# A change to a kernel

A Trainium2 kernel in raw Bass. Each change is traced through the code before it is run; then its result is given, and at the end why.

## The inputs

From the reference program:

~~~python
kernel_name = 'mk_prb_d1_jaxref_r2_24aaca'
_drawn_inputs = setup_inputs
def setup_inputs(seed: int=0):
    np.random.seed(seed)
    _w = jnp.asarray
    def _L0_attn_setup():
        import jax, jax.numpy as jnp
        import numpy as np
        EMB = 512
        HEADS = 16
        HEAD_DIM = EMB // HEADS
        key = jax.random.key(seed)
        ks = jax.random.split(key, 5)
        B, N = (2, 1024)
        x = jax.random.normal(ks[0], (B, N, EMB), dtype=jnp.float32)
        lim_qkv = 1.0 / np.sqrt(EMB)
        qkv_w = jax.random.uniform(ks[1], (3 * EMB, EMB), minval=-lim_qkv, maxval=lim_qkv, dtype=jnp.float32)
        qkv_b = jax.random.uniform(ks[2], (3 * EMB,), minval=-lim_qkv, maxval=lim_qkv, dtype=jnp.float32)
        proj_w = jax.random.uniform(ks[3], (EMB, EMB), minval=-lim_qkv, maxval=lim_qkv, dtype=jnp.float32)
        proj_b = jax.random.uniform(ks[4], (EMB,), minval=-lim_qkv, maxval=lim_qkv, dtype=jnp.float32)
        return {'x': x, 'qkv_w': qkv_w, 'qkv_b': qkv_b, 'proj_w': proj_w, 'proj_b': proj_b}
    _L0_attn_in = _L0_attn_setup()
    def _L0_ffn_setup():
        import jax, jax.numpy as jnp
        import numpy as np
        TOP_K = 2
        key = jax.random.key(seed)
        ks = jax.random.split(key, 6)
        B, S, D, E = (8, 2048, 512, 8)
        s = 1.0 / np.sqrt(D)
        return {'x': jax.random.normal(ks[0], (B, S, D), dtype=jnp.float32), 'Wr': jax.random.normal(ks[1], (D, E), dtype=jnp.float32) * s, 'br': jnp.zeros((E,), dtype=jnp.float32), 'W1': jax.random.normal(ks[2], (E, D, D), dtype=jnp.float32) * s, 'b1': jnp.zeros((E, D), dtype=jnp.float32), 'W2': jax.random.normal(ks[3], (E, D, D), dtype=jnp.float32) * s, 'b2': jnp.zeros((E, D), dtype=jnp.float32)}
    _L0_ffn_in = _L0_ffn_setup()
    _d = {'L0_attn_x': _L0_attn_in['x'], 'L0_attn_qkv_w': _L0_attn_in['qkv_w'], 'L0_attn_qkv_b': _L0_attn_in['qkv_b'], 'L0_attn_proj_w': _L0_attn_in['proj_w'], 'L0_attn_proj_b': _L0_attn_in['proj_b'], 'L0_ffn_Wr': _L0_ffn_in['Wr'], 'L0_ffn_br': _L0_ffn_in['br'], 'L0_ffn_W1': _L0_ffn_in['W1'], 'L0_ffn_b1': _L0_ffn_in['b1'], 'L0_ffn_W2': _L0_ffn_in['W2'], 'L0_ffn_b2': _L0_ffn_in['b2']}
    _x0 = _d['L0_attn_x']
    _d['L0_attn_x'] = jax.random.normal(jax.random.fold_in(jax.random.key(seed), 1), (4, 2048, 512), dtype=_x0.dtype)
    del _x0
    return _d
def setup_inputs(seed=0):
    import zlib
    import numpy as np
    out = dict(_drawn_inputs(seed))
    spreads = {'L0_ffn_br': (0.0, 0.1), 'L0_ffn_b1': (0.0, 0.1), 'L0_ffn_b2': (0.0, 0.1)}
    factors = {'L0_attn_qkv_w': 3.531, 'L0_attn_qkv_b': 4.175, 'L0_attn_proj_b': 3.037}
    for name, (base, spread) in spreads.items():
        noise = np.random.default_rng([zlib.crc32(name.encode()), seed]).standard_normal(out[name].shape)
        drawn = base * np.exp(spread * noise) if base else spread * noise
        out[name] = jnp.asarray(drawn.astype(out[name].dtype))
    for name, factor in factors.items():
        out[name] = (out[name] * factor).astype(out[name].dtype)
    return out
~~~

## The kernel

This version passes the check below. Parts that the changes do not touch are left out, as marked.

~~~python
import concourse.bass as bass
from concourse import mybir
from collections import namedtuple
from contextlib import ExitStack
F32 = mybir.dt.float32
F32R = mybir.dt.float32r
U32 = mybir.dt.uint32
ALU = mybir.AluOpType
ACT = mybir.ActivationFunctionType
AX = mybir.AxisListType
P = 128
B, N, C = 4, 2048, 512
H, D = 16, 32
E = 8
EPS = 1e-5
SCALE = float(D) ** -0.5
CC = C // P
TOK = 512
NCH = N // TOK
TT = TOK // P
HQ = H // 4
NQ = B * HQ
KT = N // P
def since(base, count):
    return max(base + count, 0) if isinstance(base, int) else base + count
Front = namedtuple("Front", "at space ident ident_ok ones unit_max row_max shift head_ld q_ld unit_ready bank_read max_done rows_ready "
                            "shift_done shift_ld ones_ok")
def next_place(nc):
    return -(-nc.sbuf_base // 32) * 32
def front_keys(front):
    return front.space[0:3 * D + 1, 0:4 * N].rearrange("p (h n) -> p h n", n=N)
def front_queries(front, qc):
    at = 4 * N + qc * 4 * TOK
    return front.space[0:3 * D + 1, at:at + 4 * TOK].rearrange("p (h n) -> p h n", n=TOK)
def dense_stage(nc, front, x, x0, wqkvT, qk_bT, v_b, wr, br, w1, b1T, w2, b2, proj_b, qh_d, ql_d, kh_d, kl_d, v_d, y_d):
    NW = 3 * C
    WP = 2 * C
    ORDER = ["qk"] * 8 + ["v"] * 4 + ["h", "h", "t"] * 4
    PER = {k: ORDER.count(k) for k in ("qk", "v", "h", "t")}
    ctx = ExitStack()
    with ctx:
        def sb(name, shape, dt):
            return ctx.enter_context(nc.sbuf_tensor(name, shape, dt))
        def sem(name):
            return ctx.enter_context(nc.semaphore(name))
        wq_flat = [front.space[:, i * CC * NW:(i + 1) * CC * NW] for i in range(2)]
        wq_hi, wq_lo = (w.rearrange("p (c n) -> p c n", n=NW) for w in wq_flat)
# ... lines 48 to 54 stand in the diff
        h_hi = sb("h_hi", [P, 2, TOK], F32R)
        h_lo = sb("h_lo", [P, 2, TOK], F32R)
        qk_hi = sb("qk_hi", [P, 2, TOK], F32R)
        qk_lo = sb("qk_lo", [P, 2, TOK], F32R)
        v_out = sb("v_out", [P, 2, C], F32)
        y_out = sb("y_out", [P, 2, C], F32)
        x_res = sb("x_res", [P, 2, C], F32)
        v_bias = sb("v_bias", [P, C], F32)
        p_bias = sb("p_bias", [P, C], F32)
        y_bias = sb("y_bias", [P, C], F32)
        qk_bias = sb("qk_bias", [P, 8], F32)
        b1_sb = sb("b1_sb", [P, 2, CC], F32)
        ident, ident_ok = front.ident, front.ident_ok
# ... lines 68 to 77 left out
        br_sb = sb("br_sb", [B, E], F32)
        score = sb("score", [B, E], F32)
        top = sb("top", [B, E], F32)
        top_i = sb("top_i", [B, E], U32)
# ... lines 82 to 87 stand in the diff
        stage_ld = [sem(f"stage_ld{i}") for i in range(2)]
        flat_ld = [sem(f"flat_ld{i}") for i in range(3)]
        w_hi_done, w_lo_done = sem("w_hi_done"), sem("w_lo_done")
        x_ld = [sem(f"x_ld{i}") for i in range(TT)]
        ln_step, var_summed, var_ready, rstd_done, ln_done = sem("ln_step"), sem("var_summed"), sem("var_ready"), sem("rstd_done"), sem("ln_done")
        ready = {k: sem(f"{k}_ready") for k in ("qk", "v", "h", "t")}
        t_hi, t_lo = sem("t_hi"), sem("t_lo")
        qk_hi_done, qk_lo_done = sem("qk_hi_done"), sem("qk_lo_done")
        v_done, gelu_done, h_hi_done, h_lo_done, h_used = (
            sem(n) for n in ("v_done", "gelu_done", "h_hi_done", "h_lo_done", "h_used"))
        emptied = {"qk": qk_lo_done, "v": v_done, "h": gelu_done, "t": t_lo}
        o_ready, y_added, y_done = sem("o_ready"), sem("y_added"), sem("y_done")
        qk_st = [sem(f"qk_st{i}") for i in range(2)]
        v_st = [sem(f"v_st{i}") for i in range(2)]
        y_st = [sem(f"y_st{i}") for i in range(2)]
        res_ld = [sem(f"res_ld{i}") for i in range(2)]
        b1_ld, bias_half, bias_done = sem("b1_ld"), sem("bias_half"), sem("bias_done")
        NPRE = CC * NW // WP
        NEXP = 2 * 2 * CC * C // WP
# ... lines 107 to 129 left out
                return o_ready, b * NCH * TT + i * TT
            return h_used, since(b * NCH * 7, i * 7 + max(j - 1, 0))
        def bank_of_t(n):
            return n if n < TT else (8 + 4 + 3 * (n % TT) + 2) % 4
# ... lines 134 to 144 stand in the diff
                sp.dma_start(x0_sb, x0).then_inc(x0_ld, 16)
                for t in range(TT):
                    sp.dma_start(xt[:, t, :], x[t * P:(t + 1) * P, :]).then_inc(x_ld[t], 16)
                sp.dma_start(wr_sb[:, :, :], wr.rearrange("(c p) e -> p c e", p=P)).then_inc(const_ld, 16)
# ... lines 149 to 159 left out
                for t in range(TT):
                    sp.wait_ge(ready["t"], t + 1)
                    sp.dma_start(xt[:, t, :], x[TOK + t * P:TOK + (t + 1) * P, :]).then_inc(x_ld[t], 16)
# ... lines 163 to 165 left out
                def load_piece(b, pick, m):
                    e, mat, c2 = m // 4, m // 2 % 2, m % 2
                    sp.wait_ge(w_lo_done, b * NEXP + NPRE + m - 1)
                    src = (w1, w2)[mat][bass.ds(pick[e], 1), c2 * 2 * P:(c2 + 1) * 2 * P, :]
                    sp.dma_start(stage[:, m % 2, :].rearrange("p (c n) -> p c n", n=C),
# ... lines 171 to 176 stand in the diff
                        sp.wait_ge(qk_st[i], B * NCH * 4 * 32)
                    for qc in range(2):
# ... lines 179 to 185 stand in the diff
                def turn(b, last):
                    def load_first_bias(pick):
                        sp.wait_ge(gelu_done, b * NCH * PER["h"])
                        for e in range(2):
                            sp.dma_start(b1_sb[:, e, :], b1T[bass.ds(pick[e], 1), :, :].rearrange("a p c -> (a p) c")).then_inc(b1_ld, 16)
                    def load_second_bias(pick):
                        sp.wait_ge(y_added, b * NCH * TT)
                        for e in range(2):
# ... lines 194 to 199 stand in the diff
                            sp.wait_ge(qk_lo_done, b * NCH * 8 + i * 8 + m + 1)
                            sp.dma_start(hi_d[bass.ds(b * HQ + m % 4, 1), :, dst].rearrange("a p n -> (a p) n"),
                                         qk_hi[:, m % 2, :].bitcast(F32)).then_inc(qk_st[m % 2], 16)
                            sp.dma_start(lo_d[bass.ds(b * HQ + m % 4, 1), :, dst].rearrange("a p n -> (a p) n"),
                                         qk_lo[:, m % 2, :].bitcast(F32)).then_inc(qk_st[m % 2], 16)
# ... lines 205 to 211 left out
                        for t in range(TT):
                            sp.wait_ge(v_done, b * NCH * TT + i * TT + t + 1)
# ... lines 214 to 223 left out
                        if not (last and i >= NCH - 2):
                            for t in range(TT):
                                sp.wait_ge(ready["t"], b * NCH * TT + i * TT + TT + t + 1)
                                sp.dma_start(xt[:, t, :], x[bass.ds(tok + 2 * TOK + t * P, P), :]).then_inc(x_ld[t], 16)
# ... lines 228 to 236 left out
                        for t in range(TT):
                            if i == 0 and t < 2:
                                sp.wait_ge(bias_half, b + 1)
                            else:
                                sp.wait_ge(y_added, b * NCH * TT + i * TT + t - 1)
# ... lines 242 to 251 left out
                sp.dma_start(front_queries(front, 0)[3 * D:3 * D + 1, :, :].bitcast(F32), front.shift[:, :].bitcast(F32)).then_inc(front.shift_ld, 16)
                for i in range(2):
                    sp.wait_ge(qk_st[i], B * NCH * 4 * 32)
# ... lines 255 to 257 left out
            def _(pool):
                pool.memset(ident[:, :], 0.0).then_inc(zeroed, 1)
                pool.wait_ge(zeroed, 1)
                pool.affine_select(out=ident[:, :], in_=ident[:, :], compare_op=ALU.not_equal, fill=1.0, base=0,
                                   pattern=[[-1, P]], channel_multiplier=1).then_inc(ident_ok, 1)
                def inverse_deviation(rows, cols, count):
                    pool.wait_ge(var_ready, count)
                    pool.tensor_tensor(rstd[0:rows, 0:cols], var_eps[0:rows, 0:cols], minus_half[0:rows, 0:cols],
# ... lines 266 to 271 left out
                def turn(b, last):
                    for i in range(NCH):
                        if not (last and i == NCH - 1):
                            inverse_deviation(P, TT, b * NCH + i + 3)
                        for j in range(8):
# ... lines 277 to 281 left out
                            if last and i == NCH - 1 and 2 <= j < 6:
                                pool.wait_ge(ready["v"], B * NCH * TT)
                                pool.wait_ge(h_lo_done, b * NCH * 8 + n + 1)
                                pool.memset(front_keys(front)[3 * D:3 * D + 1, j - 2, :].bitcast(F32), 1.0).then_inc(front.ones_ok, 1)
                                pool.wait_ge(front.ones_ok, j)
                        for t in range(TT):
# ... lines 288 to 290 left out
                            pool.wait_ge(y_added, b * NCH * TT + n + 1)
# ... lines 292 to 295 left out
            def _(act):
                def transposed_hi(b, n, s, t):
                    act.wait_ge(ready["t"], b * NCH * TT + n + 1)
                    act.activation(xnT_hi[:, s, :, t * P:(t + 1) * P],
                                   rot[bank_of_t(n)][:, :].rearrange("p (c n) -> p c n", n=P), ACT.Copy).then_inc(t_hi, 1)
                def expert(b, m):
                    act.wait_ge(stage_ld[m % 2], 16 * (2 if m % 2 else 1) + 16 * (NEXP // 2 * b + m // 2 + 1))
                    if not is_first(b):
                        if m < 2:
                            act.wait_ge(ready["h"], b * NCH * 8 - 4)
                        elif m < 4:
                            act.wait_ge(h_used, b * NCH * 7 - 3)
                        elif m < 6:
                            act.wait_ge(ready["h"], b * NCH * 8)
# ... lines 310 to 313 left out
                for k in range(NPRE):
# ... lines 315 to 318 left out
                    act.activation(wq_hi[:, :, k * PW:(k + 1) * PW], pre_place[k], ACT.Copy).then_inc(w_hi_done, 1)
                def turn(b, last):
                    for i in range(NCH):
                        for m in range(8):
                            n = i * 8 + m
                            act.wait_ge(ready["qk"], b * NCH * 8 + n + 1)
                            if n == 0:
                                act.wait_ge(const_ld, 80)
                            act.wait_ge(qk_st[m % 2], since(b * NCH * 4 * 32, (n // 2) * 32))
                            act.activation(qk_hi[:, m % 2, :], rot[m % 4][:, :], ACT.Identity,
# ... lines 329 to 333 left out
                        for j in range(8):
# ... lines 335 to 337 left out
                            act.wait_ge(ready["h"], b * NCH * 8 + n + 1)
                            act.wait_ge(h_lo_done, since(b * NCH * 8, n - 1))
                            act.activation(h_f[:, j % 2, :], rot[bank_of_h(j, last and i == NCH - 1)][:, :], ACT.Gelu,
                                           bias=b1_sb[:, j // 4, j % 4:j % 4 + 1]).then_inc(gelu_done, 1)
# ... lines 342 to 351 left out
                act.wait_ge(front.rows_ready, 1)
                act.activation(front.shift[:, :], rot[0][0:4 * TT, 0:P], ACT.Copy, scale=-1.0).then_inc(front.shift_done, 1)
            @block.vector
            def _(dve):
                dve.wait_ge(x0_ld, 16)
                def combine(rows, cols, stepped, count):
                    r, c = slice(0, rows), slice(0, cols)
# ... lines 359 to 363 left out
                    dve.scalar_tensor_tensor(out=mean_gap[r, c], in0=mean_gap[r, c], scalar=C / 4.0, in1=mean_gap[r, c],
# ... lines 365 to 369 left out
                    dve.tensor_scalar(var_eps[r, c], var_eps[r, c], 1.0 / C, EPS, ALU.mult, ALU.add).then_inc(var_ready, 1)
# ... lines 371 to 384 left out
                def transposed_lo(b, n, s, t):
                    dve.wait_ge(t_hi, b * NCH * TT + n + 1)
                    dst = slice(t * P, (t + 1) * P)
                    dve.tensor_tensor(xnT_lo[:, s, :, dst], rot[bank_of_t(n)][:, :].rearrange("p (c n) -> p c n", n=P),
                                      xnT_hi[:, s, :, dst].bitcast(F32), ALU.subtract).then_inc(t_lo, 1)
# ... lines 390 to 396 stand in the diff
                                             scalar=0.5 if m // 2 % 2 else 1.0,
                                             in1=we_flat[0][:, m * WP:(m + 1) * WP].bitcast(F32),
                                             op0=ALU.mult, op1=ALU.subtract).then_inc(w_lo_done, 1)
# ... lines 400 to 407 left out
                dve.tensor_copy(x0T[:, :, :], rot[0][:, 0:CC * B].rearrange("p (c b) -> p c b", b=B)).then_inc(x0_sbd, 1)
                for t in range(TT):
                    norm_apply(0, 0, t)
                for k in range(NPRE):
# ... lines 412 to 415 left out
                    dve.tensor_tensor(wq_lo[:, :, k * PW:(k + 1) * PW], pre_place[k],
                                      wq_hi[:, :, k * PW:(k + 1) * PW].bitcast(F32), ALU.subtract).then_inc(w_lo_done, 1)
                    if k == 2:
                        dve.wait_ge(x0_sc, 1)
                        dve.wait_ge(const_ld, 80)
                        dve.tensor_tensor(score[:, :], acc[0][0:B, 0:E], br_sb[:, :], ALU.add).then_inc(x0_step, 1)
# ... lines 422 to 433 left out
                def turn(b, last):
                    for i in range(NCH):
                        for m in range(8):
                            n = i * 8 + m
                            dve.wait_ge(qk_hi_done, b * NCH * 8 + n + 1)
                            dve.wait_ge(qk_st[m % 2], since(b * NCH * 4 * 32, (n // 2) * 32))
                            dve.scalar_tensor_tensor(out=qk_lo[:, m % 2, :], in0=rot[m % 4][:, :], scalar=qk_bias[:, m:m + 1],
                                                     in1=qk_hi[:, m % 2, :].bitcast(F32), op0=ALU.add,
                                                     op1=ALU.subtract).then_inc(qk_lo_done, 1)
                            if i == 0 and is_first(b) and m in FIRST_M:
# ... lines 444 to 449 stand in the diff
                                elif m == 5:
                                    norm_combine(b, i + 1)
                                elif m >= 6:
                                    norm_apply(b, i + 1, 2 * (m - 6))
                                    norm_apply(b, i + 1, 2 * (m - 6) + 1)
                        for t in range(TT):
                            n = i * TT + t
# ... lines 457 to 462 stand in the diff
                            if end:
                                units(first_unit(j), UNITS[j][0])
                            dve.wait_ge(gelu_done, b * NCH * 8 + n + 1)
                            dve.wait_ge(*used_hidden(b, i, j))
# ... lines 467 to 472 stand in the diff
                                expert_lo(b, FIRST_J[j])
                            if i == 0 and not is_first(b) and j in LATE_J:
                                expert_lo(b, LATE_J[j])
# ... lines 476 to 479 left out
                        for t in range(TT):
                            n = i * TT + t
                            dve.wait_ge(o_ready, b * NCH * TT + n + 1)
                            dve.wait_ge(res_ld[t % 2], b * (NCH * TT // 2 + 1) * 16 + (n // 2 + 2) * 16)
# ... lines 484 to 495 stand in the diff
            def _(pe):
                pe.wait_ge(ident_ok, 1)
                pe.wait_ge(x0_norm, 1)
                for c in range(CC):
                    last_op = pe.transpose(rot[0][:, c * B:(c + 1) * B], x0_sb[:, c * P:(c + 1) * P], ident[0:B, 0:B])
                last_op.then_inc(x0_tr, 1)
                pe.wait_ge(x0_sbd, 1)
                def transpose_tile(b, n, t):
                    pe.wait_ge(ln_done, b * NCH * TT + n + 1)
                    for c in range(CC):
                        op = pe.transpose(rot[bank_of_t(n)][:, c * P:(c + 1) * P], xt[:, t, c * P:(c + 1) * P], ident[:, :])
                    op.then_inc(ready["t"], 1)
                def split_product(out, pairs, start, stop):
                    for k, ((lh, ll), (rh, rl)) in enumerate(pairs):
                        pe.matmul(out, lh, rh, start=start and k == 0, stop=False)
                        pe.matmul(out, lh, rl, start=False, stop=False)
                        op = pe.matmul(out, ll, rh, start=False, stop=stop and k == len(pairs) - 1)
                    return op
                for t in range(TT):
                    transpose_tile(0, t, t)
                pe.wait_ge(const_ld, 80)
                for c in range(CC):
                    last_op = pe.matmul(acc[0][0:B, 0:E], x0T[:, c, :], wr_sb[:, c, :], start=(c == 0), stop=(c == CC - 1))
# ... lines 519 to 534 stand in the diff
                        if j < 8:
                            if j < 2:
                                pe.wait_ge(v_done, B * NCH * TT - 3 + j)
                            else:
                                pe.wait_ge(gelu_done, B * NCH * 8 - 8 + j - 1)
                            e, cols = j // 4, slice(j % 4 * P, (j % 4 + 1) * P)
# ... lines 541 to 557 stand in the diff
                                                   k == 0, k == 7)
                                if k == 7:
                                    op.then_inc(o_ready, 1)
                                elif t == TT - 1:
# ... lines 562 to 574 stand in the diff
                        pe.wait_ge(t_hi, b * NCH * TT + (i + 1) * TT)
                        pe.wait_ge(t_lo, b * NCH * TT + (i + 1) * TT)
                        u = 0
                        for m in range(8):
                            if i == 0 and is_first(b):
                                pe.wait_ge(w_lo_done, m * P // PW + 1)
# ... lines 581 to 596 stand in the diff
                            continue
                        for j in range(9):
                            if j < 8:
                                if i == 0:
                                    pe.wait_ge(w_lo_done, b * NEXP + NPRE + j // 4 * 4 + 2)
                                pe.wait_ge(*used_bank(b, i, u, last))
                                e, cols = j // 4, slice(j % 4 * P, (j % 4 + 1) * P)
                                split_product(rot[u % 4][:, :], [((we_hi[:, e, 0, c, cols], we_lo[:, e, 0, c, cols]), (xnT_hi[:, s, c, :], xnT_lo[:, s, c, :]))
                                                                 for c in range(CC)], True, True).then_inc(ready["h"], 1)
# ... lines 606 to 611 left out
                            if j > 0:
# ... lines 613 to 617 left out
                                for t in range(TT):
                                    if k == 0 and i == 0 and is_first(b):
                                        pe.wait_ge(x0_step, 1)
                                    if k == 0:
                                        pe.wait_ge(y_added, since(b * NCH * TT, i * TT + t + 1 - TT))
                                    rows = slice(t * P, (t + 1) * P)
                                    op = split_product(acc[t][:, :], [((h_hi[:, k % 2, rows], h_lo[:, k % 2, rows]),
# ... lines 625 to 632 left out
def attention_stage(nc, front, qh_d, ql_d, kh_d, kl_d, v_d, inv_d, o_d, proj_wT, y_d, out):
    R = 3 * D
    QC = N // TOK
    UN = 4 * TT * (N // 512)
    NP = KT // 2
    QR = 4 * TOK // P
# ... lines 639 to 651 left out
    with ctx:
        def sb(name, shape, dt):
            return ctx.enter_context(nc.sbuf_tensor(name, shape, dt))
        def sem(name):
            return ctx.enter_context(nc.semaphore(name))
        keys1_at = next_place(nc)
        keys1 = sb("k_x1", [P, 4, N], F32R)
        queries_at = next_place(nc)
        queries = [sb(f"q_x{i}", [P, 4, TOK], F32R) for i in range(2, QC)]
        k_x = [front_keys(front), keys1[0:R + 1, :, :]]
        q_x = [front_queries(front, i) for i in range(2)] + [q[0:R + 1, :, :] for q in queries]
        v_sb = [sb(f"v_sb{i}", [P, KT, P], F32) for i in range(2)]
        p_sb = sb("p_sb", [P, SLOTS, 4, TOK], F32)
        p_pair = sb("p_pair", [P, 4, 4, TOK], F32)
        ident, ones, unit_max, row_max, shift = front.ident, front.ones, front.unit_max, front.row_max, front.shift
        o_raw = sb("o_raw", [P, TOK], F32)
        sum_raw = sb("sum_raw", [P, TOK], F32)
        o_inv = sb("o_inv", [P, TOK], F32)
        sum_t = sb("sum_t", [P, QR], F32)
        inv_t = sb("inv_t", [P, QR], F32)
        st_ps = [ctx.enter_context(nc.psum_tensor(f"st_ps{i}", [P, TOK], F32)) for i in range(SB)]
        mx_ps = [ctx.enter_context(nc.psum_tensor(f"mx_ps{i}", [P, 512], F32)) for i in range(RING)]
        o_ps = ctx.enter_context(nc.psum_tensor("o_ps", [P, TOK], F32))
        def old_keys(piece):
            return front.space[:, piece * CC * TOK:(piece + 1) * CC * TOK].rearrange("p (c n) -> p c n", n=TOK)
        def unrounded(name, at):
            return nc.alloc_sbuf_tensor_at(name, [P, CC, TOK], F32, offset=at)[:, :, :]
        piece = CC * TOK * 4
# ... lines 680 to 688 left out
        w_ld, w_hi_done, w_lo_done = sem("w_ld"), sem("w_hi_done_c"), sem("w_lo_done_c")
        first_ld, first_hi, last_joined = sem("first_ld"), sem("first_hi"), sem("last_joined")
        o_ld = [sem(f"o_ld{i}") for i in range(NCH)]
        y_ld = [sem(f"y_ld{i}") for i in range(NCH)]
        out_st = [sem(f"out_st{i}") for i in range(NCH)]
        hi_done, lo_done, prod_done, out_added = sem("hi_done"), sem("lo_done"), sem("prod_done"), sem("out_added")
        k_ld = [sem(f"k_ld{i}") for i in range(2)]
        q_ld = front.q_ld
        v_ld = [sem(f"v_ld{i}") for i in range(2)]
        shift_ld, o_st = front.shift_ld, sem("o_st")
        ones_ok, unit_ready, bank_read, max_done = front.ones_ok, front.unit_ready, front.bank_read, front.max_done
        st_ready, rows_ready = sem("st_ready"), front.rows_ready
        pv_done, sum_done = sem("pv_done"), sem("sum_done")
        exp_done, o_copied, shift_done = sem("exp_done"), sem("o_copied"), front.shift_done
        inv_done, o_done = sem("inv_done"), sem("o_done")
        pair_done, joined = sem("pair_done"), sem("joined")
        sum_ld, inv_st, inv_ld = sem("sum_ld"), sem("inv_st"), sem("inv_ld")
# ... lines 706 to 710 left out
        FIRST = sum(s.count("U") for s in STEPS[AHEAD:])
        PARTS_AT = [at for _, _, _, at in PARTS]
        FILLS = [(j, i, step) for j in range(NP) for i, step in enumerate(STEPS[j]) if step in "UTZ"]
        PLACE = {(j, i): p for p, (j, i, _) in enumerate(FILLS)}
        PLACES = -(-len(FILLS) // RING) * RING
        TURNED = [p for p, (_, _, step) in enumerate(FILLS) if step == "T"][0]
        UNIT_PLACE = [p for p, (j, _, step) in enumerate(FILLS) if step == "U" and j >= AHEAD]
# ... lines 718 to 759 left out
        with nc.Block() as block:
            @block.sync
            def _(sp):
                def load_keys(it, u, h, part):
                    sp.dma_start(k_x[u][part * D:(part + 1) * D, h, :].bitcast(F32),
                                 (kh_d, kh_d, kl_d)[part][it, h * D:(h + 1) * D, :]).then_inc(k_ld[u], 16)
# ... lines 766 to 768 left out
                def load_query_part(it, qc, part):
                    src = (qh_d, ql_d, qh_d)[part]
                    sp.dma_start(q_x[qc][part * D:(part + 1) * D, :, :].bitcast(F32),
                                 src[it, :, qc * TOK:(qc + 1) * TOK].rearrange("(h d) n -> d h n", d=D)).then_inc(q_ld[qc], 16)
# ... lines 773 to 779 left out
                def spread_sums(read):
                    sp.wait_ge(bank_read, read)
                    sp.dma_start(sum_t[:, :], sum_raw[0:P:D, :]).then_inc(sum_ld, 16)
# ... lines 783 to 785 left out
                def spread_inverse(count):
# ... lines 787 to 789 left out
                    for h in range(4):
                        sp.dma_start(o_inv[h * D:(h + 1) * D, :], inv_d[h, :].partition_broadcast(D)).then_inc(inv_ld, 16)
# ... lines 792 to 800 left out
                def turn(L, first, last):
                    for g in range(G):
                        u, qc = g // QC, g % QC
# ... lines 804 to 817 left out
                        def load_out(part, score):
                            sp.wait_ge(st_ready, L * G * SK + g * SK + score)
                            rows = slice(part * P, (part + 1) * P)
                            if qc == 0:
                                sp.dma_start(w_f[:, part, :], proj_wT[rows, :]).then_inc(w_ld, 16)
                            elif qc == 1:
                                sp.dma_start(o_first[:, part, :], o_d[part, :, 0:TOK]).then_inc(first_ld, 16)
                            elif qc == 2:
                                sp.wait_ge(pv_done, (L * G + QC) * KT)
                                sp.dma_start(y_in[0][:, part, :], y_d[rows, :]).then_inc(y_ld[0], 16)
                            else:
                                sp.dma_start(o_in[1][:, part, :], o_d[part, :, TOK:2 * TOK]).then_inc(o_ld[1], 16)
# ... lines 830 to 850 left out
                def load_o(b, i):
                    sp.dma_start(o_in[i], o_d[bass.ds(b * HQ, HQ), :, i * TOK:(i + 1) * TOK].rearrange("q p n -> p q n")).then_inc(o_ld[i], 16)
                def load_y(b, i):
                    sp.dma_start(y_in[i], y_d[bass.ds(b * N + i * TOK, TOK), :].rearrange("(t p) n -> p t n", p=P)).then_inc(y_ld[i], 16)
                def store_out(b, i):
                    sp.wait_ge(out_added, b * NCH * TT + (i + 1) * TT)
                    sp.dma_start(out[bass.ds(b * N + i * TOK, TOK), :].rearrange("(t p) n -> p t n", p=P), y_in[i]).then_inc(out_st[i], 16)
# ... lines 858 to 955 left out
            def _(act):
                def turn_shift(count):
                    act.wait_ge(rows_ready, count)
# ... lines 959 to 1007 left out
            def _(dve):
                def unit(base, n):
                    dve.wait_ge(unit_ready, base + n + 1)
                    dve.reduce_max(unit_max[:, n // 4, n % 4:n % 4 + 1], mx_ps[UNIT_PLACE[n] % RING][:, :], AX.X).then_inc(bank_read, 1)
                def rows(count, read):
                    dve.wait_ge(bank_read, read)
                    dve.wait_ge(rows_ready, count - 1)
                    dve.reduce_max(row_max[:, :], unit_max[:, :, :], AX.X).then_inc(max_done, 1)
                def gather(groups, at, place, read):
                    dve.wait_ge(sum_done, groups * NS + PARTS_BY[at])
                    if at == PARTS_AT[0]:
                        if not (isinstance(groups, int) and groups == 0):
                            dve.wait_ge(sum_ld, groups * 16)
                        dve.tensor_copy(sum_raw[:, :], mx_ps[place % RING][:, :]).then_inc(bank_read, 1)
                    else:
                        dve.wait_ge(bank_read, read)
                        dve.tensor_tensor(sum_raw[:, :], mx_ps[place % RING][:, :], sum_raw[:, :], ALU.add).then_inc(bank_read, 1)
# ... lines 1025 to 1091 left out
                def turn(L, first, last):
                    for g in range(G):
                        for j in range(NP):
# ... lines 1095 to 1100 left out
                            units = 0
                            for i, step in enumerate(STEPS[j]):
                                if step == "U":
                                    n, units = unit_at(j, i), units + 1
                                    if not (last and g + ahead >= G):
                                        if n == 0:
                                            dve.wait_ge(max_done, L * G + g + 2)
# ... lines 1108 to 1150 left out
            def _(pe):
                def emptied(L, g, place, first, last):
                    if place - RING == TURNED:
                        pe.wait_ge(shift_done, L * G + g + 2)
                    elif not (first and reads(g, place - RING, first, last) == 0):
                        pe.wait_ge(bank_read, read_count(L, g, place - RING, first, last))
                def unit(n, u, qc):
                    h, t, kc = n // (4 * TT), n // 4 % TT, n % 4
                    pe.matmul(mx_ps[UNIT_PLACE[n] % RING][:, :], q_x[qc][0:R, h, t * P:(t + 1) * P], k_x[u][0:R, h, kc * 512:(kc + 1) * 512],
                              start=True, stop=True).then_inc(unit_ready, 1)
# ... lines 1161 to 1163 left out
                def values(L, n, u, kt):
                    pe.wait_ge(exp_done, L * G * SK + 4 * n + 4)
                    for h in range(4):
                        rows = slice(h * D, (h + 1) * D)
# ... lines 1168 to 1182 left out
                def out_product(i, t, n, bank):
                    c, rows = n // 3, slice(t * P, (t + 1) * P)
# ... lines 1185 to 1206 left out
                def turn(L, first, last):
                    for g in range(G):
                        u, qc = g // QC, g % QC
# ... lines 1210 to 1288 left out
def block_kernel(nc, x, qkv_wT, qk_bT, v_b, proj_wT, proj_b, wr, br, w1, b1T, w2, b2, out):
    def scratch(name, shape):
        return nc.dram_tensor(name, shape, F32, kind="Internal").ap()
    qh_d, ql_d, kh_d, kl_d, o_d = (scratch(n, (NQ, P, N)) for n in ("q_hi_d", "q_lo_d", "k_hi_d", "k_lo_d", "o_d"))
# ... lines 1293 to 1298 left out
    with ctx:
        front = Front(at=next_place(nc),
                      space=ctx.enter_context(nc.sbuf_tensor("front", [P, 4 * N + 2 * 4 * TOK], F32R)),
                      ident=ctx.enter_context(nc.sbuf_tensor("ident", [P, P], F32)),
                      ident_ok=ctx.enter_context(nc.semaphore("ident_ok")),
                      unit_max=ctx.enter_context(nc.sbuf_tensor("unit_max", [P, 4 * TT, N // 512], F32)),
                      row_max=ctx.enter_context(nc.sbuf_tensor("row_max", [P, 4 * TT], F32)),
                      ones=ctx.enter_context(nc.sbuf_tensor("ones", [P, D], F32)),
                      shift=ctx.enter_context(nc.sbuf_tensor("shift", [4 * TT, P], F32R)),
                      rows_ready=ctx.enter_context(nc.semaphore("rows_ready")),
                      shift_done=ctx.enter_context(nc.semaphore("shift_done")),
                      shift_ld=ctx.enter_context(nc.semaphore("shift_ld")),
                      head_ld=[ctx.enter_context(nc.semaphore(f"head_ld{i}")) for i in range(4)],
                      q_ld=[ctx.enter_context(nc.semaphore(f"q_ld{i}")) for i in range(N // TOK)],
                      unit_ready=ctx.enter_context(nc.semaphore("unit_ready")),
                      bank_read=ctx.enter_context(nc.semaphore("bank_read")),
                      max_done=ctx.enter_context(nc.semaphore("max_done")),
                      ones_ok=ctx.enter_context(nc.semaphore("ones_ok")))
# ... lines 1317 to 1345 left out
~~~

## The check

Each version is built for the chip and then run in the instruction-level simulator with its race detector on. The run must end, and the outputs must be finite and agree with the reference within bounds. A version can fail by a data race, a semaphore race, a deadlock, NaN or inf, wrong values, a read of memory that it has not written, or a refusal by the build. The simulator fills memory that was never written with NaN and refuses most reads of bytes that still belong to an earlier tile. The race detector takes semaphore waits and drains, with what follows from them, as order. Queue order serves between TensorE's matmuls and transposes, except in the row-tile case below; on another engine it does not order a compute instruction's write after an earlier compute instruction's read, whatever the distance. It also counts as data races, when nothing orders them, two engines on one PSUM bank and 32-partition quadrant, reads included; two matmuls from different row tiles of one tiling mode into one bank and quadrant; and two Pool instructions in which different Q7 cores both read or both write the same 16 partitions, the cores being counted from each operand's start partition. A wait on an engine's compute instruction covers its earlier compute instructions. Most reads of SBUF or PSUM bytes last written under another tensor's name are refused, padding included.

## Change 1, to the kernel above

~~~diff
--- before.py
+++ after.py
@@ -48,7 +48,9 @@
         we_hi = sb("we_hi", [P, 2, 2, CC, C], F32R)
         we_lo = sb("we_lo", [P, 2, 2, CC, C], F32R)
         stage = sb("stage", [P, 2, WP], F32)
+        xt_at = next_place(nc)
         xt = sb("xt", [P, TT, C], F32)
+        old_xt = nc.alloc_sbuf_tensor_at("old_xt", [P, N], F32R, offset=xt_at)
         xnT_hi = sb("xnT_hi", [P, 2, CC, TOK], F32R)
         xnT_lo = sb("xnT_lo", [P, 2, CC, TOK], F32R)
         h_f = sb("h_f", [P, 2, TOK], F32)
@@ -82,6 +84,7 @@
         top_row = sb("top_row", [1, B * E], U32)
         rot = [ctx.enter_context(nc.psum_tensor(f"rot{i}", [P, 512], F32)) for i in range(4)]
         acc = [ctx.enter_context(nc.psum_tensor(f"acc{i}", [P, 512], F32)) for i in range(TT)]
+        early_ld = [sem(f"early_ld{i}") for i in range(3)]
         const_ld, x0_ld, row_ld, zeroed = (sem(n) for n in ("const_ld", "x0_ld", "row_ld", "zeroed"))
         x0_norm, x0_tr, x0_sbd, x0_sc, x0_step, x0_top = (
             sem(n) for n in ("x0_norm", "x0_tr", "x0_sbd", "x0_sc", "x0_step", "x0_top"))
@@ -134,11 +137,21 @@
         def bank_of_h(j, end):
             return j % 2 if end else (8 + 4 + 3 * (j // 2) + j % 2) % 4
         UN = 4 * TT * (N // 512)
-        UNITS = [(0, 0)] * 3 + [(4, 8)] * 5 + [(0, 4)]
+        EARLY_HEADS = 2
+        EARLY_UNITS = EARLY_HEADS * UN // 4
+        UNITS_OF = [0] * 2 + [4] * 6 + [2] * 4
         AHEAD_UNITS = 16
-        assert sum(sum(u) for u in UNITS) == UN
+        UNITS = [(0, 0)] * 3 + [(2, 6)] * 5 + [(0, 8)]
+        TURN_AT = 8
+        assert sum(UNITS_OF) == EARLY_UNITS and sum(sum(u) for u in UNITS) == UN - EARLY_UNITS + AHEAD_UNITS
         def first_unit(j):
-            return sum(sum(u) for u in UNITS[:j])
+            return EARLY_UNITS + sum(sum(u) for u in UNITS[:j])
+        def unit_bank(n):
+            return acc[n % 4] if n < EARLY_UNITS else rot[2 + n % 2]
+        assert first_unit(TURN_AT - 1) == UN
+        free = NCH % 2
+        early_q = xnT_lo[0:3 * D, free, :, :]
+        early_k = [xnT_hi[0:3 * D, free, :, :].rearrange("p c n -> p (c n)"), old_xt[0:3 * D, :]]
         with nc.Block() as block:
             @block.sync
             def _(sp):
@@ -171,6 +184,17 @@
                                  src.rearrange("a (c p) n -> (a p) c n", p=P)).then_inc(stage_ld[m % 2], 16)
                 for m in range(2):
                     load_piece(0, picked(0), m)
+                def load_early():
+                    for i in range(2):
+                        sp.wait_ge(qk_st[i], NCH * 4 * 32)
+                    sp.wait_ge(ready["h"], B * NCH * 8 - 8)
+                    sp.wait_ge(ready["t"], B * NCH * TT)
+                    for part, src in enumerate((qh_d, ql_d, qh_d)):
+                        sp.dma_start(early_q[part * D:(part + 1) * D, :, :].bitcast(F32),
+                                     src[0, :, 0:TOK].rearrange("(h d) n -> d h n", d=D)).then_inc(early_ld[2], 16)
+                    for h in range(EARLY_HEADS):
+                        for part, src in enumerate((kh_d, kh_d, kl_d)):
+                            sp.dma_start(early_k[h][part * D:(part + 1) * D, :].bitcast(F32), src[0, h * D:(h + 1) * D, :]).then_inc(early_ld[h], 16)
                 def load_front():
                     sp.wait_ge(ready["v"], B * NCH * TT)
                     for i in range(2):
@@ -179,7 +203,7 @@
                         for part, src in enumerate((qh_d, ql_d, qh_d)):
                             sp.dma_start(front_queries(front, qc)[part * D:(part + 1) * D, :, :].bitcast(F32),
                                          src[0, :, qc * TOK:(qc + 1) * TOK].rearrange("(h d) n -> d h n", d=D)).then_inc(front.q_ld[qc], 16)
-                        for h in range(2 * qc, 2 * qc + 2):
+                        for h in range(EARLY_HEADS * (1 - qc), EARLY_HEADS * (1 - qc) + 2):
                             for part, src in enumerate((kh_d, kh_d, kl_d)):
                                 sp.dma_start(front_keys(front)[part * D:(part + 1) * D, h, :].bitcast(F32),
                                              src[0, h * D:(h + 1) * D, :]).then_inc(front.head_ld[h], 16)
@@ -194,6 +218,8 @@
                             sp.dma_start(x_res[:, e, :], b2[bass.ds(pick[e], 1), :].rearrange("a n -> (a n)").partition_broadcast(P)).then_inc(res_ld[e], 16)
                     for i in range(NCH):
                         tok = b * N + i * TOK
+                        if last and i == NCH - 1:
+                            load_early()
                         for m in range(8):
                             hi_d, lo_d = ((qh_d, ql_d), (kh_d, kl_d))[m // 4]
                             dst = slice(i * TOK, (i + 1) * TOK)
@@ -390,7 +416,7 @@
                 def units(start, count):
                     for n in range(start, start + count):
                         dve.wait_ge(front.unit_ready, n + 1)
-                        dve.reduce_max(front.unit_max[:, n % UN // 4, n % 4:n % 4 + 1], rot[2 + n % 2][:, :], AX.X).then_inc(front.bank_read, 1)
+                        dve.reduce_max(front.unit_max[:, n % UN // 4, n % 4:n % 4 + 1], unit_bank(n)[:, :], AX.X).then_inc(front.bank_read, 1)
                 def expert_lo(b, m):
                     dve.wait_ge(w_hi_done, NEXP * b + NPRE + m + 1)
                     dve.scalar_tensor_tensor(out=we_flat[1][:, m * WP:(m + 1) * WP], in0=stage[:, m % 2, :],
@@ -444,6 +470,8 @@
                                 expert_lo(b, FIRST_M[m])
                             if i == 0 and not is_first(b) and m in LATE_M:
                                 expert_lo(b, LATE_M[m])
+                            if last and i == NCH - 1:
+                                units(sum(UNITS_OF[:m]), UNITS_OF[m])
                             if not (last and i == NCH - 1):
                                 if 1 <= m < 5:
                                     norm_stats(b, i + 1, m - 1)
@@ -457,6 +485,8 @@
                             dve.wait_ge(ready["v"], b * NCH * TT + n + 1)
                             dve.wait_ge(v_st[t % 2], since(b * NCH * TT // 2 * 16, (n // 2) * 16))
                             dve.tensor_tensor(v_out[:, t % 2, :], rot[t % 4][:, :], v_bias[:, :], ALU.add).then_inc(v_done, 1)
+                            if last and i == NCH - 1:
+                                units(sum(UNITS_OF[:8 + t]), UNITS_OF[8 + t])
                         end = last and i == NCH - 1
                         for j in range(8):
                             n = i * 8 + j
@@ -467,6 +497,10 @@
                             dve.tensor_copy(h_hi[:, j % 2, :], h_f[:, j % 2, :]).then_inc(h_hi_done, 1)
                             if end:
                                 units(first_unit(j) + UNITS[j][0], UNITS[j][1])
+                            if end and j == TURN_AT - 2:
+                                dve.wait_ge(front.bank_read, UN)
+                                dve.reduce_max(front.row_max[:, :], front.unit_max[:, :, :], AX.X).then_inc(front.max_done, 1)
+                                dve.wait_ge(front.max_done, 1)
                             if j % 2 and not (last and i == NCH - 1):
                                 transposed_lo(b, i * TT + TT + j // 2, (i + 1) % 2, j // 2)
                             if i == 0 and is_first(b) and j in FIRST_J:
@@ -484,12 +518,7 @@
                             dve.wait_ge(y_st[t % 2], since(b * NCH * TT // 2 * 16, (n // 2) * 16))
                             dve.tensor_tensor(y_out[:, t % 2, :], acc[t][:, :], x_res[:, t % 2, :], ALU.add).then_inc(y_added, 1)
                             if end:
-                                units(first_unit(8) + t, 1)
-                        if end:
-                            dve.wait_ge(front.bank_read, UN)
-                            dve.reduce_max(front.row_max[:, :], front.unit_max[:, :, :], AX.X).then_inc(front.max_done, 1)
-                            dve.wait_ge(front.max_done, 1)
-                            units(UN, AHEAD_UNITS)
+                                units(first_unit(8) + UNITS[8][1] // TT * t, UNITS[8][1] // TT)
                 for b in range(B):
                     turn(b, b == B - 1)
             @block.tensor
@@ -519,16 +548,35 @@
                 last_op.then_inc(x0_sc, 1)
                 def unit(n):
                     qc, h, t, kc = n // UN, n % UN // (4 * TT), n // 4 % TT, n % 4
-                    if n % UN == 0:
+                    early = n < EARLY_UNITS
+                    if n == 0:
+                        pe.wait_ge(early_ld[2], 48)
+                    if n == EARLY_UNITS or n == UN:
                         pe.wait_ge(front.q_ld[qc], 48)
                     if n % (4 * TT) == 0:
-                        pe.wait_ge(front.head_ld[h], 48)
-                    if n < 2:
-                        pe.wait_ge(v_done, B * NCH * TT - 1 + n)
+                        pe.wait_ge(early_ld[h] if early else front.head_ld[h], 48)
+                    if n < 4:
+                        pe.wait_ge(y_added, B * NCH * TT - 2 * TT + n + 1)
+                    elif early:
+                        pe.wait_ge(front.bank_read, n - 3)
+                    elif n < EARLY_UNITS + 2:
+                        pe.wait_ge(v_done, B * NCH * TT - 1 + n - EARLY_UNITS)
                     else:
                         pe.wait_ge(front.bank_read, n - 1)
-                    pe.matmul(rot[2 + n % 2][:, :], front_queries(front, qc)[0:3 * D, h, t * P:(t + 1) * P],
-                              front_keys(front)[0:3 * D, h, kc * 512:(kc + 1) * 512], start=True, stop=True).then_inc(front.unit_ready, 1)
+                    queries = early_q if early else front_queries(front, qc)
+                    keys = early_k[h] if early else front_keys(front)[0:3 * D, h, :]
+                    pe.matmul(unit_bank(n)[:, :], queries[0:3 * D, h, t * P:(t + 1) * P], keys[:, kc * 512:(kc + 1) * 512],
+                              start=True, stop=True).then_inc(front.unit_ready, 1)
+                def with_units(out, pairs, u):
+                    n = sum(UNITS_OF[:u])
+                    for c in range(CC):
+                        op = split_product(out, pairs[c:c + 1], c == 0, c == CC - 1)
+                        if c < CC - 1:
+                            for k in range(UNITS_OF[u] * c // CC, UNITS_OF[u] * (c + 1) // CC):
+                                unit(n + k)
+                    for k in range(UNITS_OF[u] * (CC - 1) // CC, UNITS_OF[u]):
+                        unit(n + k)
+                    return op
                 def last_hidden(s):
                     for j in range(9):
                         n = first_unit(j)
@@ -541,17 +589,21 @@
                             for c in range(CC):
                                 op = split_product(rot[bank_of_h(j, True)][:, :], [((we_hi[:, e, 0, c, cols], we_lo[:, e, 0, c, cols]),
                                                                                     (xnT_hi[:, s, c, :], xnT_lo[:, s, c, :]))], c == 0, c == CC - 1)
-                                if UNITS[j][0]:
-                                    unit(n + c)
+                                for k in range(UNITS[j][0] * c // CC, UNITS[j][0] * (c + 1) // CC):
+                                    unit(n + k)
                             op.then_inc(ready["h"], 1)
                         n += UNITS[j][0]
                         if j > 0:
                             k = j - 1
                             pe.wait_ge(h_hi_done, B * NCH * 8 - 8 + k + 1)
                             pe.wait_ge(h_lo_done, B * NCH * 8 - 8 + k + 1)
+                            if j == TURN_AT:
+                                pe.wait_ge(front.max_done, 1)
+                                pe.wait_ge(gelu_done, B * NCH * 8 - 1)
+                                pe.transpose(rot[0][0:4 * TT, 0:P], front.row_max[:, :], ident[:, :]).then_inc(front.rows_ready, 1)
                             for t in range(TT):
-                                if k == 0:
-                                    pe.wait_ge(y_added, B * NCH * TT - 2 * TT + t + 1)
+                                if k == 0 and t == 0:
+                                    pe.wait_ge(front.bank_read, EARLY_UNITS)
                                 rows = slice(t * P, (t + 1) * P)
                                 op = split_product(acc[t][:, :], [((h_hi[:, k % 2, rows], h_lo[:, k % 2, rows]),
                                                                    (we_hi[:, k // 4, 1, k % 4, :], we_lo[:, k // 4, 1, k % 4, :]))],
@@ -562,13 +614,8 @@
                                     op.then_inc(h_used, 1)
                                 for m in range(UNITS[j][1] * t // TT, UNITS[j][1] * (t + 1) // TT):
                                     unit(n + m)
-                    for n in range(UN, UN + 2):
-                        unit(n)
-                    pe.wait_ge(front.max_done, 1)
-                    pe.wait_ge(gelu_done, B * NCH * 8 - 1)
-                    pe.transpose(rot[0][0:4 * TT, 0:P], front.row_max[:, :], ident[:, :]).then_inc(front.rows_ready, 1)
-                    for n in range(UN + 2, UN + AHEAD_UNITS):
-                        unit(n)
+                    for h in range(4):
+                        pe.wait_ge(front.head_ld[h], 48)
                 def turn(b, last):
                     for i in range(NCH):
                         s = i % 2
@@ -581,16 +628,22 @@
                             if m > 0:
                                 pe.wait_ge(*used_bank(b, i, u, last))
                             cols = slice(m * P, (m + 1) * P)
-                            split_product(rot[u % 4][:, :], [((wq_hi[:, c, cols], wq_lo[:, c, cols]), (xnT_hi[:, s, c, :], xnT_lo[:, s, c, :]))
-                                                             for c in range(CC)], True, True).then_inc(ready["qk"], 1)
+                            pairs = [((wq_hi[:, c, cols], wq_lo[:, c, cols]), (xnT_hi[:, s, c, :], xnT_lo[:, s, c, :])) for c in range(CC)]
+                            if last and i == NCH - 1:
+                                with_units(rot[u % 4][:, :], pairs, u).then_inc(ready["qk"], 1)
+                            else:
+                                split_product(rot[u % 4][:, :], pairs, True, True).then_inc(ready["qk"], 1)
                             u += 1
                         if i == 0 and is_first(b):
                             pe.wait_ge(w_lo_done, NPRE)
                         for t in range(TT):
                             pe.wait_ge(*used_bank(b, i, u, last))
                             rows = slice(t * P, (t + 1) * P)
-                            split_product(rot[u % 4][:, :], [((xnT_hi[:, s, c, rows], xnT_lo[:, s, c, rows]), (wq_hi[:, c, 2 * C:], wq_lo[:, c, 2 * C:]))
-                                                             for c in range(CC)], True, True).then_inc(ready["v"], 1)
+                            pairs = [((xnT_hi[:, s, c, rows], xnT_lo[:, s, c, rows]), (wq_hi[:, c, 2 * C:], wq_lo[:, c, 2 * C:])) for c in range(CC)]
+                            if last and i == NCH - 1:
+                                with_units(rot[u % 4][:, :], pairs, u).then_inc(ready["v"], 1)
+                            else:
+                                split_product(rot[u % 4][:, :], pairs, True, True).then_inc(ready["v"], 1)
                             u += 1
                         if last and i == NCH - 1:
                             last_hidden(s)
~~~

### Trace

1. The hunks in order.
 - Buffers: `old_xt` F32R [P, 2048] is placed at `xt_at`, over `xt`.
 - Semaphores: three `early_ld` are added.
 - Constants: `EARLY_UNITS`, `UNITS_OF`, new `UNITS`, `TURN_AT`, `unit_bank`, and `early_q`/`early_k` views of `xnT_lo`/`xnT_hi` slot 0 and `old_xt`.
 - SP: `load_early`; head order in `load_front`; the call at the last chunk.
 - DVE: units read `unit_bank(n)`; units follow qk and v; the row maximum moves to j=6; two units follow each y tile.
 - PE: new waits and operands in `unit`; `with_units`; transpose moved to j=8; `y_added` wait replaced by `bank_read`; tail replaced by `head_ld` waits; qk and v products go through `with_units`.

2. Counts. UN = 4·4·4 = 64 and EARLY_UNITS = 2·64//4 = 32. `UNITS_OF` sums to 0+24+8 = 32. `UNITS` sums to 5·8+8 = 48 = 64−32+16. first_unit(3)=32, first_unit(6)=56, first_unit(7)=64, first_unit(8)=72. Both asserts hold, and the total of 80 units equals the former 64+16, so the `unit_ready` and `bank_read` totals handed to the next stage are unchanged.

3. Does `old_xt` fit? `xt` is 4·512·4 = 8192 bytes per partition, and [P, 2048] F32R is also 8192. The address comes from `next_place`, as `keys1_at` does. All of rows 0:96 are written under `old_xt` by three DMAs before any matmul reads that name. `early_q` and `early_k[0]` keep the names `xnT_lo` and `xnT_hi`. Naming closes.

4. Are the overwritten bytes dead? The last chunk has s = 3%2 = 1, so slot 0 holds chunk 2. `load_early` waits `ready["h"]` ≥ 128−8 = 120, and 3·32+24 = 120 is the last hidden product of chunk 2, the last reader of slot 0. PE had waited for `t_hi` and `t_lo` of that chunk, so the ACT and DVE accesses precede as well. For `xt`, `ready["t"]` ≥ 64 covers all 64 transposes, each behind `ln_done`. The x load is guarded by `not (last and i >= NCH - 2)`, so nothing refills `xt`. Closed.

5. Are the sources stored? `qk_st[i]` ≥ 512 is turn 0's total per parity: 4 chunks · 4 columns · 32. Could increments of different stores mix? The two stores of a slot share a semaphore, but the next pair follows `qk_lo_done`, which follows DVE's wait for every earlier pair. By turn 3 the semaphore is past 512 in order. The Trainium skill's DMA page warns that two DMAs in flight on one semaphore can satisfy a partial count; here 512 is a full boundary. `early_ld` is awaited only at 48, all three DMAs.

6. Does SP's new wait block anything? It comes after SP's chunk 2 stores, and needs PE work of chunk 2 only. PE's first unit lies in u=2 of chunk 3 and needs `early_ld`, which needs none of chunk 3's work. No cycle.

7. `with_units` trips. For count 4, units follow c=0,1,2 and the last follows c=3. For count 2, the c=1 range is 0..1, c=2 is empty, and the tail is 1..2. The returned `op` is the c=3 product, so `ready["qk"]` does not depend on the trailing unit. Its outputs are `rot[u % 4]`, apart from the units' acc banks.

8. Early bank order. Units 0..3 wait `y_added` 57..60, chunk 2's reads of acc[0..3]. Unit 4 waits `bank_read` 1, unit 31 waits 28: the unit four back. DVE reads units 0..3 after its m=2 subtraction, which needs only the product issued before unit 3. At u=7, unit 23 waits `bank_read` 20, which DVE reaches after m=6. At u=8, unit 24 waits 21, given after m=7. At the end DVE reads 30 and 31 after v tile 3. None of these waits points forward.

9. Is the removal of the per-t `y_added` wait safe? At k=0, t=0 PE waits `bank_read` 32, so all acc reads by units are done; the y reads were awaited by units 0..3. The wait precedes the other t on the same queue. `start` clears the bank's `has_written` bits, not its data, so the first k=0 matmul overwrites the bank and early scores do not remain.

10. Late units. Unit 32 goes to rot[2] after `v_done` 63, unit 33 to rot[3] after 64. Hidden products use rot[0] and rot[1] (`j % 2`). Unit 34 waits 33. At j=3 units 32 and 33 sit in the hidden product; DVE reads them before its gelu wait. Units 34..39 sit in the k=2 product; unit 36 waits 35, which DVE gives after h_hi of j=3. That needs gelu of j=3, whose product is already issued, and `h_used` for k=1. It proceeds.

11. Operands. Unit 32 waits `q_ld[0]` and `head_ld[2]`, unit 48 `head_ld[3]`, unit 64 `q_ld[1]` and `head_ld[0]`. `load_front` loads heads 2,3 with qc=0 and 0,1 with qc=1, three DMAs each, and rows 0:96 match. Head 1 is awaited in the PE tail. Front's row 96 is not read by units.

12. The row maximum. At j=6 DVE reads units 58..63, waits `bank_read` 64, reduces, and waits `max_done`. Unit 64 then overwrites `unit_max[:, 0, 0]`, after that wait, so the write-after-read is ordered. PE at j=8 waits `max_done` and `gelu_done` 127, which is j=6, the last user of rot[0]. Gelu of j=7 uses rot[1]. ACT's shift read waits `rows_ready`. Could DVE at j=7 wait on PE j=8? It needs units 64..71, all issued at PE j=7. No.

13. Tail: units 72+2t and 73+2t follow o_ready of tile t. Unit 74 waits `bank_read` 73, given after y tile 0, which needs only o_ready of t=0. Unit 72 waits 71, from DVE j=7. The Trainium skill's PSUM page calls for guarding by bank, and each bank write here waits for its reader.

14. Some helper lines (`used_bank`, parts of the y store and `load_front`'s call) are left out and unchanged. The riskiest new access is DMA into `xt` and xnT slot 0 during the last chunk, closed by `ready["h"]` at 120 and `ready["t"]` at 64. No race, cycle or wrong index was found; a pass is forecast.

Verdict before the run: it passes the check (chance of passing: 86 in 100).

### Result

The version passed the check. It also gave the right result on a Trainium2 chip.

## Why change 1 passed

A near version failed with a data race:

~~~text
PsumBankConflict: PSUM bank conflict (core 0): DVE READ(rot2) and the earlier PE WRITE(rot2) both use PSUM bank 2, partitions 0-31, and nothing orders them: the earlier instruction is PE instruction #5560 and engine DVE is only synchronized with PE instructions through #5555.
Prior Instruction I-11424 :  PE Matmult wait:S[bank_read]>=33 out=[dt.float32@rot2_set:[[512, 128], [1, 512]]] in=[dt.float32r@front_set+5120:[[12288, 96], [1, 512]], dt.float32r@front_set+9216:[[12288, 96], [1, 128]]] start_tensor_calc=True stop_tensor_calc=True tile_size=(128, 128) tile_position=(0, 0)  update:S[unit_ready]++1
[cut]
~~~

From that version to this one:

~~~diff
--- before.py
+++ after.py
@@ -590,6 +590,6 @@
                                 op = split_product(rot[bank_of_h(j, True)][:, :], [((we_hi[:, e, 0, c, cols], we_lo[:, e, 0, c, cols]),
                                                                                     (xnT_hi[:, s, c, :], xnT_lo[:, s, c, :]))], c == 0, c == CC - 1)
-                                if UNITS[j][0]:
-                                    unit(n + c)
+                                for k in range(UNITS[j][0] * c // CC, UNITS[j][0] * (c + 1) // CC):
+                                    unit(n + k)
                             op.then_inc(ready["h"], 1)
                         n += UNITS[j][0]
~~~

The place that could most easily have broken is the hidden product in `last_hidden`. `UNITS` went from `(4, 8)` to `(2, 6)`, while the loop still has CC = 4 trips. The line that keeps it right is `for k in range(UNITS[j][0] * c // CC, UNITS[j][0] * (c + 1) // CC):`, which issues one unit at c=1 and one at c=3.

The near version kept `if UNITS[j][0]: unit(n + c)`. At j=3, n=32, that issues 32 to 35. Then `n += UNITS[j][0]` moves n to 34, and the k=2 product issues 34 to 39, so 34 and 35 run twice.

The message's write waits `bank_read>=33` with key offset 5120 and query offset 9216. That is unit 34: 2·2048 + 2·512 and 8192 + 2·512. Likely it is the second issue, whose wait was already met. DVE's read of unit 34 needs only the first issue, plus j=3's gelu. The last matmul behind that gelu as #5555, then unit 35, three matmuls and the second unit 34, gives #5560 exactly.

The rule, from the message and the check: two engines on one PSUM bank and quadrant need an order. The old `(4, 8)` protected the same line, since 4 equals CC.

The trace in hindsight. The forecast was right. Step 10 decided it: units 32 and 33 in the hidden product at j=3 and 34 to 39 in the k=2 product, each number once, with unit 34 waiting `bank_read` 33. It gave that placement without quoting the loop that yields it. The simulator pass settles the checker's view of the overlays in steps 3 to 5 and of the waits in steps 8 to 13. The chip's right result agrees for that run. Step 10's `h_used` claim and step 14's remark on unchanged helpers rest partly on left-out lines.

To carry over. When a change alters how many interleaved operations a loop should carry, run the loop by hand and check that each index is issued exactly once. A duplicate passes its own already-met semaphore wait and rewrites a bank still being read.
